# A change to a kernel

A Trainium2 kernel in Tile for eight cores. Each change is traced through the code before it is run; then its result is given, and at the end why.

## The inputs

From the reference program:

~~~python
kernel_name = 'mk_cond_resid_d1_seqx_r2_b8e4bc'
_drawn_inputs = setup_float32
def setup_float32(seed: int=0):
    np.random.seed(seed)
    _w = jnp.asarray
    def _rec_inputs():
        import jax
        import jax.numpy as jnp
        _rk = jax.random.key(0)
        x = 7.22e-05 + 1 * jax.random.normal(jax.random.fold_in(_rk, 1), (128, 128, 512), jnp.float32)
        _lenS = 128 - jax.random.randint(jax.random.fold_in(_rk, 7), (128,), 0, max(1, 128 // 4) + 1, jnp.int32)
        _lenS2 = 128 - jax.random.randint(jax.random.fold_in(_rk, 8), (128,), 0, max(1, 128 // 4) + 1, jnp.int32)
        cond_8 = jax.random.uniform(jax.random.fold_in(_rk, 11), (128, 8), jnp.float32, 0.0, 0.999837)
        return (x, cond_8)
    x, cond_8 = _rec_inputs()
    def _L0_cond_setup():
        import jax, jax.numpy as jnp
        import numpy as np
        key = jax.random.key(0)
        k1, k2, k3, k4, k5 = jax.random.split(key, 5)
        B, N, T, O, G = (32, 128, 512, 512, 8)
        x = jax.random.normal(k1, (B, N, T), dtype=jnp.float32)
        y = jax.random.uniform(k2, (B, G), dtype=jnp.float32)
        weight = jax.random.normal(k3, (G, O, T), dtype=jnp.float32) * (1.0 / np.sqrt(T))
        mask = jax.random.uniform(k4, (O, T), dtype=jnp.float32)
        bias = jax.random.normal(k5, (O,), dtype=jnp.float32)
        return {'x': x, 'y': y, 'weight': weight, 'mask': mask, 'bias': bias}
    _L0_cond_all = _L0_cond_setup()
    _L0_cond_in = {k: v for k, v in _L0_cond_all.items() if k in ('weight', 'mask', 'bias')}
    del _L0_cond_all
    return {'x': x, 'cond_8': cond_8, 'L0_cond_weight': _L0_cond_in['weight'], 'L0_cond_mask': _L0_cond_in['mask'], 'L0_cond_bias': _L0_cond_in['bias']}
def setup_float32(seed=0):
    import zlib
    import numpy as np
    out = dict(_drawn_inputs(seed))
    spreads = {}
    factors = {}
    for name, (base, spread) in spreads.items():
        noise = np.random.default_rng([zlib.crc32(name.encode()), seed]).standard_normal(out[name].shape)
        drawn = base * np.exp(spread * noise) if base else spread * noise
        out[name] = jnp.asarray(drawn.astype(out[name].dtype))
    for name, factor in factors.items():
        out[name] = (out[name] * factor).astype(out[name].dtype)
    return out
def setup_inputs():
    return {k: jnp.asarray(v).astype(jnp.bfloat16) for k, v in setup_float32(0).items()}
~~~

## The kernel

This version passes the check below.

~~~python
import numpy as np
import ml_dtypes
from concourse import mybir
from concourse.libnrt import get_dma_mask_from_physical
from concourse.replica_groups import CoreAddress, logical_to_physical_core_id
BF = mybir.dt.bfloat16
F32 = mybir.dt.float32
MULT = mybir.AluOpType.mult
ADD = mybir.AluOpType.add
PE, ACT, DVE, POOL, SP = (
    mybir.EngineType.PE,
    mybir.EngineType.Activation,
    mybir.EngineType.DVE,
    mybir.EngineType.Pool,
    mybir.EngineType.SP,
)
def input_shard_spec():
    return {
        "x": (("core_a", "core_b", "hbm"), None, None),
        "cond_8": (("core_a", "core_b", "hbm"), None),
    }
def _phys(arm, rank):
    return logical_to_physical_core_id(arm.logical - arm.logical % 8 + rank, arm.node_id_4)
def _consts():
    c = np.zeros((128, 144), np.float32)
    c[:, :128] = np.eye(128)
    for p in range(128):
        c[p, 128 + p // 8] = 1.0
    return c.astype(ml_dtypes.bfloat16)
def kernel(tc, ins, outs):
    nc = tc.nc
    x, y, w = ins["x"], ins["cond_8"], ins["L0_cond_weight"]
    mask, bias, out = ins["L0_cond_mask"], ins["L0_cond_bias"], outs[0]
    cdram = nc.inline_tensor(_consts(), name="consts")
    with (
        tc.sbuf_pool(name="keep", bufs=1) as keep,
        tc.sbuf_pool(name="wbp", bufs=5) as wbp,
        tc.psum_pool(name="pf", bufs=4) as pf,
        tc.psum_pool(name="po", bufs=3) as po,
        tc.psum_pool(name="pt", bufs=1) as pt,
    ):
        recv = keep.tile([128, 7, 8, 1024], BF, name="recv")
        cst = keep.tile([128, 144], BF, name="cst")
        ysb = keep.tile([16, 8], BF, name="ysb")
        brow = keep.tile([1, 512], BF, name="brow")
        ones = keep.tile([1, 128], BF, name="ones")
        yrep = keep.tile([16, 16, 8], BF, name="yrep")
        ybd = keep.tile([128, 16, 16], BF, name="ybd")
        bsb = keep.tile([128, 512], BF, name="bsb")
        xs = [[keep.tile([128, 4, 256], BF, name=f"x{u}{h}") for h in range(2)] for u in range(4)]
        xt = [keep.tile([128, 4, 4, 128], BF, name=f"xt{u}") for u in range(4)]
        wq = [keep.tile([128, 8, 512], BF, name=f"w{q}") for q in range(4)]
        mt = [keep.tile([128, 4, 128], BF, name=f"mt{q}") for q in range(4)]
        ident, delta = cst[:, :128], cst[:, 128:144]
        mraw = [keep.tile([128, 2, 512], BF, name=f"mr{h}") for h in range(2)]
        shared = [recv[:], wq[2][:], wq[3][:]]
        with (
            tc.manual_schedule(engines={PE, ACT, DVE, POOL, SP}),
            tc.collective(replica_groups=[list(range(8))], shared_outs=shared, sems=35) as cc,
        ):
            def load_x(u, b0=0, b1=4, queue=nc.sync, hs=(0, 1)):
                for h in hs:
                    queue.dma_start(
                        out=xs[u][h][:, b0:b1, :],
                        in_=x[4 * u + b0 : 4 * u + b1, :, 256 * h : 256 * h + 256].rearrange("b n o -> n b o"),
                    )
            def load_m(h, queue=nc.sync):
                queue.dma_start(
                    out=mraw[h][:], in_=mask[256 * h : 256 * h + 256, :].rearrange("(s p) t -> p s t", p=128)
                )
            def load_w(q, c0=0, c1=8, queue=nc.sync):
                queue.dma_start(
                    out=wq[q][:, c0:c1, :].rearrange("p c t -> p (c t)"),
                    in_=w[:, 128 * q : 128 * q + 128, :].rearrange("g (j c) t -> j g c t", c=8)[:, :, c0:c1, :]
                    .rearrange("j g c t -> j g (c t)"),
                )
            def push(arm, out_ap, in_ap, sem):
                root = _phys(arm, 0)
                cc.remote_dma(
                    out_ap,
                    in_ap,
                    remote_sem=sem,
                    pid=CoreAddress.from_physical(root).pnc,
                    routing_id=arm.pa.rid,
                    dma_engine_mask=get_dma_mask_from_physical(arm.pa.phys, root),
                )
            def engines(arm, rank):
                return bin(get_dma_mask_from_physical(_phys(arm, rank), _phys(arm, 0))).count("1")
            def weights():
                return wbp.tile([128, 4, 4, 128], BF, name="wb")
            def bank():
                return pf.tile([128, 512], F32, name="fp")
            nc.gpsimd.memset(ones[:], 1.0)
            load_w(0, 0, 4)
            nc.sync.dma_start(out=cst[:], in_=cdram[:])
            nc.sync.dma_start(out=ysb[:], in_=y[:])
            load_m(0)
            nc.sync.dma_start(out=brow[:], in_=bias[:].unsqueeze(0))
            load_x(0, 0, 2)
            load_w(0, 4, 8)
            load_w(1, 0, 6)
            load_w(1, 6, 8)
            load_x(0, 2, 4)
            load_x(1)
            load_x(2)
            load_x(3, hs=(0,))
            zero = weights()
            nc.vector.memset(zero[:, 0], 0.0)
            wp = bank()
            for _ in range(9):
                nc.tensor.matmul(
                    wp[:],
                    zero[:, 0, 0, :],
                    zero[:, 0].rearrange("p b o -> p (b o)"),
                    start=True,
                    stop=True,
                    skip_group_check=True,
                )
            yp = po.tile([128, 512], F32, name="op")
            nc.vector.tensor_copy(yrep[:], ysb[:].unsqueeze(1).to_broadcast([16, 16, 8]))
            nc.tensor.matmul(
                yp[:, :16], yrep[:].rearrange("b j g -> b (j g)"), ident[:16, :16], start=True, stop=True
            )
            nc.vector.tensor_tensor(
                out=ybd[:],
                in0=yp[:, :16].unsqueeze(2).to_broadcast([128, 16, 16]),
                in1=delta.unsqueeze(1).to_broadcast([128, 16, 16]),
                op=MULT,
            )
            def mask_t(h):
                p = pt.tile([128, 1024], BF, name="tp")
                for s in range(2):
                    for t in range(4):
                        nc.tensor.transpose(
                            p[:, (4 * s + t) * 128 : (4 * s + t) * 128 + 128],
                            mraw[h][:, s, 128 * t : 128 * t + 128],
                            ident,
                        )
                for s in range(2):
                    nc.scalar.copy(mt[2 * h + s][:].rearrange("p t o -> p (t o)"), p[:, 512 * s : 512 * s + 512])
            def mask_tail(s):
                p = po.tile([128, 512], F32, name="op")
                for t in range(4):
                    nc.tensor.matmul(
                        p[:, 128 * t : 128 * t + 128],
                        mraw[1][:, s, 128 * t : 128 * t + 128],
                        ident,
                        start=True,
                        stop=True,
                        skip_group_check=True,
                    )
                nc.scalar.copy(mt[2 + s][:].rearrange("p t o -> p (t o)"), p[:])
            def bias_rows():
                p = po.tile([128, 512], F32, name="op")
                nc.tensor.matmul(p[:], ones[:], brow[:], start=True, stop=True)
                nc.vector.tensor_copy(bsb[:], p[:])
            def x_t(u, pairs=(0, 1)):
                for pair in pairs:
                    p = pt.tile([128, 1024], BF, name="tp")
                    for t in range(4):
                        for bb in range(2):
                            nc.tensor.transpose(
                                p[:, (2 * t + bb) * 128 : (2 * t + bb) * 128 + 128],
                                xs[u][t // 2][:, 2 * pair + bb, 128 * (t % 2) : 128 * (t % 2) + 128],
                                ident,
                            )
                    nc.scalar.copy(
                        xt[u][:, :, 2 * pair : 2 * pair + 2, :],
                        p[:].rearrange("p (t b n) -> p t b n", t=4, b=2),
                    )
            def add_bias(u, h, b0=0, b1=4):
                nc.gpsimd.tensor_tensor(
                    out=xs[u][h][:, b0:b1, :],
                    in0=xs[u][h][:, b0:b1, :],
                    in1=bsb[:, 256 * h : 256 * h + 256].unsqueeze(1).to_broadcast([128, b1 - b0, 256]),
                    op=ADD,
                )
            def form_mm(p, u, q, t, c0=0, c1=8):
                pv = p[:].rearrange("p (b j c) -> p c b j", b=4, c=8)
                for c in range(c0, c1):
                    nc.tensor.matmul(
                        pv[:, c],
                        wq[q][:, c, 128 * t : 128 * t + 128],
                        ybd[:, 4 * u : 4 * u + 4, :],
                        start=True,
                        stop=True,
                        skip_group_check=True,
                    )
            def form_out(ps, wb, q, b0=0, b1=4, ts=(0, 1, 2, 3), copied=(1, 3)):
                def parts(t):
                    return (
                        wb[:, t, b0:b1, :],
                        ps[t][:].rearrange("p (b o) -> p b o", b=4)[:, b0:b1, :],
                        mt[q][:, t, :].unsqueeze(1).to_broadcast([128, b1 - b0, 128]),
                    )
                for t in [t for t in ts if t in copied]:
                    dst, src, _ = parts(t)
                    nc.scalar.copy(dst, src)
                for t in [t for t in ts if t not in copied]:
                    dst, src, msk = parts(t)
                    nc.vector.tensor_tensor(out=dst, in0=src, in1=msk, op=MULT)
            def form_end(wb, q, b0=0, b1=4, copied=(1, 3)):
                ts = slice(copied[0], copied[-1] + 1, copied[1] - copied[0])
                nc.vector.tensor_tensor(
                    out=wb[:, ts, b0:b1, :],
                    in0=wb[:, ts, b0:b1, :],
                    in1=mt[q][:, ts, :].unsqueeze(2).to_broadcast([128, len(copied), b1 - b0, 128]),
                    op=MULT,
                )
            def main_mm(u, q, wb, b0=0, b1=4):
                p = po.tile([128, 512], F32, name="op")
                for b in range(b0, b1):
                    for i, t in enumerate((0, 2, 1, 3)):
                        nc.tensor.matmul(
                            p[:, 128 * b : 128 * b + 128],
                            xt[u][:, t, b, :],
                            wb[:, t, b, :],
                            start=i == 0,
                            stop=i == 3,
                            skip_group_check=True,
                        )
                return p
            def main_out(p, u, q, b0=0, b1=4):
                h, s = q // 2, q % 2
                xv = xs[u][h][:, b0:b1, 128 * s : 128 * s + 128]
                pv = p[:].rearrange("p (b o) -> p b o", b=4)[:, b0:b1, :]
                nc.vector.tensor_tensor(out=xv, in0=pv, in1=xv, op=ADD)
            def main(u, q, wb, b0=0, b1=4):
                main_out(main_mm(u, q, wb, b0, b1), u, q, b0, b1)
            groups = [
                [[1], [2], [4], [5], [6], [3], [7]],
                [[1], [2, 4], [3, 5], [6, 7]],
                [[1], [4, 5], [2, 3], [6, 7]],
            ] + [[[1], [4, 5, 2, 3], [6, 7]]] * 6
            sems = iter(cc.sems)
            wsem = {3: next(sems), 4: next(sems)}
            gsem = [[next(sems) for _ in g] for g in groups]
            slots = {}
            def ship(u, h, b0=0, b1=4):
                i = len(slots)
                slots[i] = None
                k = 4 * h + u
                def slot(rank):
                    return recv[:, rank - 1, k, 256 * b0 : 256 * b1]
                for arm in tc.SwitchCoreId([POOL, SP], n=128):
                    rank = arm.logical % 8
                    if rank:
                        src = xs[u][h][:, b0:b1, :].rearrange("n b o -> n (b o)")
                        mine = [s for g, s in zip(groups[i], gsem[i]) if rank in g]
                        push(arm, slot(rank), src, mine[0])
                        flat = [wq[q][:].rearrange("p c t -> p (c t)") for q in range(4)]
                        if i in (3, 4) and rank == 1:
                            push(arm, flat[i - 1], flat[i - 1], wsem[i])
                        if i in (1, 2):
                            load_w(2, 4 * i - 4, 4 * i, queue=nc.gpsimd)
                        if i == 3:
                            load_w(3, queue=nc.gpsimd)
                    else:
                        if i == 0:
                            cc.wait_entry_barrier(synchronizes=shared)
                        if i in (3, 4):
                            cc.wait_inc(wsem[i], engines(arm, 1), acquire=[wq[i - 1][:]])
                        for g, s in zip(groups[i], gsem[i]):
                            cc.wait_inc(s, sum(engines(arm, r) for r in g), acquire=[slot(r) for r in g])
                        for r in [0] * (1 - h) + [r for g in groups[i] for r in g] + [0] * h:
                            first = 16 * r + 4 * u
                            nc.sync.dma_start(
                                out=out[first + b0 : first + b1, :, 256 * h : 256 * h + 256].rearrange("b n o -> n b o"),
                                in_=slot(r).rearrange("n (b o) -> n b o", o=256) if r else xs[u][h][:, b0:b1, :],
                            )
            def copied(u, h):
                return (1, 2, 3) if h else (1, 3)
            def form_start(u, q):
                wb = weights()
                ps = {t: bank() for t in (0, 1)}
                for t in (0, 1):
                    form_mm(ps[t], u, q, t)
                nc.scalar.copy(wb[:, 1].rearrange("p b o -> p (b o)"), ps[1][:])
                return wb, ps
            def form_finish(u, q, wb, ps, ts):
                ps.update({t: bank() for t in (2, 3)})
                for t in (2, 3):
                    form_mm(ps[t], u, q, t)
                form_out(ps, wb, q, ts=ts, copied=copied(u, q // 2))
                form_end(wb, q, copied=copied(u, q // 2))
            mask_t(0)
            wa, wc = weights(), weights()
            ps = [bank() for _ in range(4)]
            for t in range(4):
                form_mm(ps[t], 0, 0, t, 0, 4)
            bias_rows()
            x_t(0, (0,))
            add_bias(0, 0, 0, 2)
            for t in range(4):
                form_mm(ps[t], 0, 0, t, 4, 8)
            form_out(ps, wa, 0)
            wb = weights()
            ps1 = {t: po.tile([128, 512], F32, name="op") for t in (0, 1, 2)}
            ps1[3] = bank()
            for t in range(4):
                form_mm(ps1[t], 1, 0, t)
            form_out(ps1, wb, 0, ts=(0, 1))
            form_end(wa, 0)
            form_out(ps1, wb, 0, ts=(2, 3))
            ps = [bank() for _ in range(4)]
            for t in range(4):
                form_mm(ps[t], 0, 1, t, 0, 6)
            for t in range(4):
                form_mm(ps[t], 0, 1, t, 6, 8)
            form_out(ps, wc, 1, 0, 2)
            form_end(wc, 1, 0, 2)
            main(0, 0, wa, 0, 2)
            x_t(0, (1,))
            add_bias(0, 0, 2, 4)
            form_out(ps, wc, 1, 2, 4, ts=(0,))
            main(0, 1, wc, 0, 2)
            ship(0, 0, 0, 2)
            load_x(3, queue=nc.gpsimd, hs=(1,))
            form_out(ps, wc, 1, 2, 4, ts=(1, 2, 3))
            form_end(wc, 1, 2, 4)
            x_t(1, (0,))
            add_bias(1, 0, 0, 2)
            main(0, 0, wa, 2, 4)
            form_end(wb, 0)
            main(0, 1, wc, 2, 4)
            ship(0, 0, 2, 4)
            wb1, ps = form_start(1, 1)
            x_t(1, (1,))
            add_bias(1, 0, 2, 4)
            form_finish(1, 1, wb1, ps, (0, 2, 3))
            steps = [(u, h) for h in range(2) for u in range(4)][1:]
            for k, (u, h) in enumerate(steps):
                if k:
                    form_finish(u, 2 * h, wb, ps1, (0, 2, 3))
                    if not h:
                        x_t(u, (1,))
                        add_bias(u, 0, 2, 4)
                    wb1 = weights()
                    ps = [bank() for _ in range(4)]
                    for t in range(4):
                        form_mm(ps[t], u, 2 * h + 1, t)
                    form_out(ps, wb1, 2 * h + 1, copied=copied(u, h))
                    form_end(wb1, 2 * h + 1, copied=copied(u, h))
                if (u, h) == (3, 0):
                    mask_tail(0)
                main(u, 2 * h, wb)
                nxt = steps[k + 1] if k + 1 < len(steps) else None
                if 1 <= k <= 4:
                    add_bias(k - 1, 1)
                if nxt:
                    if not nxt[1]:
                        x_t(nxt[0], (0,))
                        add_bias(nxt[0], 0, 0, 2)
                    if k:
                        wb, ps1 = form_start(nxt[0], 2 * nxt[1])
                if (u, h) == (3, 0):
                    mask_tail(1)
                for b in (0, 2):
                    main(u, 2 * h + 1, wb1, b, b + 2)
                if not k:
                    wb, ps1 = form_start(nxt[0], 2 * nxt[1])
                ship(u, h)
                if not k:
                    load_m(1, queue=nc.gpsimd)
~~~

## The check

Each version is built for the chip and then run in the instruction-level simulator with its race detector on. The run must end, and the outputs must be finite and agree with the reference within bounds. A version can fail by a data race, a semaphore race, a deadlock, NaN or inf, wrong values, a read of memory that it has not written, or a refusal by the build. The simulator fills memory that was never written with NaN and refuses most reads of bytes that still belong to an earlier tile. Tile gives a tile its slot at its first write; tiles of one tag take their slots in the order in which the code first writes them, while other ready work may be reordered; a deadlock over slots is found when the kernel is built.

## Change 1, to the kernel above

~~~diff
--- before.py
+++ after.py
@@ -56,7 +56,7 @@
         shared = [recv[:], wq[2][:], wq[3][:]]
         with (
             tc.manual_schedule(engines={PE, ACT, DVE, POOL, SP}),
-            tc.collective(replica_groups=[list(range(8))], shared_outs=shared, sems=35) as cc,
+            tc.collective(replica_groups=[list(range(8))], shared_outs=shared, sems=36) as cc,
         ):
             def load_x(u, b0=0, b1=4, queue=nc.sync, hs=(0, 1)):
                 for h in hs:
@@ -231,9 +231,10 @@
                 [[1], [2], [4], [5], [6], [3], [7]],
                 [[1], [2, 4], [3, 5], [6, 7]],
                 [[1], [4, 5], [2, 3], [6, 7]],
-            ] + [[[1], [4, 5, 2, 3], [6, 7]]] * 6
+                [[1], [4, 5], [2, 3], [6, 7]],
+            ] + [[[1], [4, 5, 2, 3], [6, 7]]] * 5
             sems = iter(cc.sems)
-            wsem = {3: next(sems), 4: next(sems)}
+            wsem = {4: next(sems), 5: next(sems)}
             gsem = [[next(sems) for _ in g] for g in groups]
             slots = {}
             def ship(u, h, b0=0, b1=4):
@@ -249,8 +250,8 @@
                         mine = [s for g, s in zip(groups[i], gsem[i]) if rank in g]
                         push(arm, slot(rank), src, mine[0])
                         flat = [wq[q][:].rearrange("p c t -> p (c t)") for q in range(4)]
-                        if i in (3, 4) and rank == 1:
-                            push(arm, flat[i - 1], flat[i - 1], wsem[i])
+                        if i in (4, 5) and rank == 1:
+                            push(arm, flat[i - 2], flat[i - 2], wsem[i])
                         if i in (1, 2):
                             load_w(2, 4 * i - 4, 4 * i, queue=nc.gpsimd)
                         if i == 3:
@@ -258,8 +259,8 @@
                     else:
                         if i == 0:
                             cc.wait_entry_barrier(synchronizes=shared)
-                        if i in (3, 4):
-                            cc.wait_inc(wsem[i], engines(arm, 1), acquire=[wq[i - 1][:]])
+                        if i in (4, 5):
+                            cc.wait_inc(wsem[i], engines(arm, 1), acquire=[wq[i - 2][:]])
                         for g, s in zip(groups[i], gsem[i]):
                             cc.wait_inc(s, sum(engines(arm, r) for r in g), acquire=[slot(r) for r in g])
                         for r in [0] * (1 - h) + [r for g in groups[i] for r in g] + [0] * h:
~~~

### Trace

1. The diff, hunk by hunk.
- `sems=35` becomes `sems=36`: the size of the collective's semaphore pool.
- `groups`: a fourth explicit entry `[[1], [4, 5], [2, 3], [6, 7]]`, and the repeated tail goes from `* 6` to `* 5`. This touches `gsem[3]` and the waits of ship 3.
- `wsem` keys go from 3, 4 to 4, 5.
- Sender: `if i in (4, 5) and rank == 1` pushes `flat[i - 2]`, that is `wq[2]` at ship 4 and `wq[3]` at ship 5.
- Root: `if i in (4, 5)` waits on `wsem[i]` and acquires `wq[i - 2]`.

2. Semaphore count. Entries 0 to 3 take 7 + 4 + 4 + 4 = 19. Five tail entries take 3 each, 15. With two for `wsem` the total is 19 + 15 + 2 = 36, equal to `sems=36`. The old count was 2 + 7 + 4 + 4 + 18 = 35. `next(sems)` never runs dry, so this closes.

3. Number of ships. `ship(0, 0, 0, 2)` is i = 0 and `ship(0, 0, 2, 4)` is i = 1. `steps` drops (0,0) and leaves (1,0), (2,0), (3,0), (0,1), (1,1), (2,1), (3,1), giving i = 2 to 8. Nine ships meet 4 + 5 = 9 entries of `groups`, so `groups[8]` exists.

4. Regrouping of ship 3, which is (2,0). Each rank finds one entry: rank 1 in `[1]`, 4 and 5 in the second, 2 and 3 in the third, 6 and 7 in the last. The root waits for `sum(engines(arm, r) for r in g)` on each and acquires those slots. The reading loop `for g in groups[i] for r in g` covers the seven ranks once. Each semaphore has one wait for its full total, so splitting `[4, 5, 2, 3]` only makes the waits finer. This closes.

5. Indices of the weight pushes. At i = 4, `flat[2]` goes into `wq[2]` under `wsem[4]`; at i = 5, `flat[3]` goes into `wq[3]` under `wsem[5]`. The root acquires `wq[2]` and `wq[3]` at the same i. Key, buffer and count (`engines(arm, 1)`) agree on both sides.

6. Source on rank 1. `wq[2]` is loaded by `load_w(2, 4 * i - 4, 4 * i, queue=nc.gpsimd)` at i = 1 (columns 0:4) and i = 2 (columns 4:8). `wq[3]` is loaded whole at i = 3. The pushes at 4 and 5 come after those loads in the code, with the same tiles as operands, so Tile orders them. In the old version `wq[3]` went out at i = 4, also after its load. The source side closes.

7. Destination on the root: who writes `wq[2]` there, and before which read? The top of the kernel calls only `load_w(0, ...)` and `load_w(1, ...)`. The `load_w(2, ...)` and `load_w(3, ...)` lines are under `if rank:`. So on rank 0 the only writer of `wq[2]` is rank 1's push, and the only wait for it is `cc.wait_inc(wsem[i], engines(arm, 1), acquire=[wq[i - 2][:]])`, now inside ship 4.

8. The first read of `wq[2]`. The trips of the step loop are:
- k = 0, (1,0): ends with `form_start(2, 0)` and ship 2.
- k = 1, (2,0): `nxt` is (3,0), `form_start(3, 0)`, ship 3.
- k = 2, (3,0): `nxt` is (0,1), so `if k:` runs `form_start(0, 2)`; only afterwards come the main products of q = 1 and `ship(3, 0)`, which is i = 4.

`form_start(0, 2)` calls `form_mm(ps[t], 0, 2, t)` for t = 0, 1, whose stationary operand is `wq[q][:, c, 128 * t : 128 * t + 128]` with q = 2. Those sixteen matmuls are written before ship 4.

9. Could the scheduler still place the wait ahead of that read? In the old code the acquire of `wq[2]` was in ship 3, at the end of k = 1, before `form_start(0, 2)`; the read depended on it. Now the acquire comes after the read in program order, so the dependence between them is read first, then acquire. PE is listed in `manual_schedule`, and nothing in `form_start` names `wsem[4]`. The earlier `cc.wait_entry_barrier(synchronizes=shared)` at i = 0 synchronises entry; it delivers no weight bytes.

10. Could rank 1's push have landed in time regardless? Rank 1 issues it in its own ship 4, after pushing the (3,0) residual from `xs[3][0]`. That residual is written by `main_out` after the q = 1 products of k = 2, which on rank 1's PE come after its own `form_start(0, 2)`. The pushed tile is 128 × 4096 bf16, 1 MiB. The Trainium skill puts the fixed cost of a DMA at about 2 µs, before the bytes are counted. The root runs the same PE sequence and does not wait for that push. Its read therefore comes before the bytes, unless the root falls far behind rank 1, and no line makes it do so.

11. What the root reads. `wq[2]` is its own `keep` tile with `bufs=1` and its own name, and no earlier tile of that tag exists. No bytes have been written there on rank 0, so the simulator's fill is NaN. The matmuls put NaN × `ybd` sums into the banks of `ps[0]` and `ps[1]`, and `nc.scalar.copy(wb[:, 1]..., ps[1][:])` carries NaN into `wb`. `form_finish(0, 2, ...)` at k = 3 reads `wq[2]` again after the acquire in code, but the t = 0, 1 parts are already spoiled. `main(0, 2, wb)` sums over all four t, so the root's rows for u = 0, h = 1 become NaN.

12. The same question for `wq[3]`. Its wait is in ship 5, which ends k = 3, (0,1). In that trip `form_mm(ps[t], 0, 3, t)` runs for all four t before `ship(0, 1)`. This is a second read ahead of its only writer.

13. A second face of the same fault: rank 1's write into the root's `wq[2]` has no order after the root's PE reads, since the sender waits for nothing from the root after the entry barrier. That is an unordered read and remote write. In time the write comes after the read, so the race shows when the push lands, while the NaN is produced at the read itself.

14. Weighing. Counts, groups and index pairs all hold. The certain fault is that the weight waits moved one ship later while the first uses stayed: `form_start(0, 2)` comes before ship 4 and the q = 3 products of (0,1) before ship 5. The root multiplies memory never written, which appears first as NaN in PSUM and `wb`. The race between rank 1's push and those reads ranks second as the first report, and a refusal of the unwritten read itself third. Forecast: the version fails, with NaN on the way.

Verdict before the run: it produces NaN or inf (chance of passing: 3 in 100).

### Result

The version read memory that it had not written, or went out of bounds.

~~~text
concourse.bass_interp.WorkerFailure: Worker process crashed during simulation: 1 (exit code 1)
Worker 1 raised RuntimeError: Attempt to read data for sbuf tensor w2_131 (id: 28) accessed memory that's uninitialized
~~~

## Trying a fix

Step 8 found this, step 12 its twin in `wq[3]`: `w2_131` is `wq[2]`, read uninitialized by `form_start(0, 2)` before ship 4 declares its count. "Worker 1" names a process, likely the root's. Declaring both counts one ship earlier suffices; the later pushes can stay.

~~~diff
--- before.py
+++ after.py
@@ -260,6 +260,6 @@
                         if i == 0:
                             cc.wait_entry_barrier(synchronizes=shared)
-                        if i in (4, 5):
-                            cc.wait_inc(wsem[i], engines(arm, 1), acquire=[wq[i - 2][:]])
+                        if i in (3, 4):
+                            cc.wait_inc(wsem[i + 1], engines(arm, 1), acquire=[wq[i - 1][:]])
                         for g, s in zip(groups[i], gsem[i]):
                             cc.wait_inc(s, sum(engines(arm, r) for r in g), acquire=[slot(r) for r in g])
~~~

Here `wait_inc` holds no engine, so ship 3 can declare `wsem[4]` and ship 4 `wsem[5]` before the first reads of `wq[2]` and `wq[3]`; those reads then wait for the bytes. The root stalls until rank 1 pushes, and rank 1 waits for nothing from the root after entry, so no cycle arises. The total stays at 36 semaphores. The remaining risk is a rule on a declaration that stands in an earlier switch than its push. Chance of passing: 88 in 100.

The patched version passed the check.

The run confirms the patch on the simulator (it was not run on a chip). It cures the fault: the root's reads of `wq[2]` and `wq[3]` now wait for rank 1's bytes. Both later pushes, the regrouping and `sems=36` stay. Given up is the root's freedom to go past `form_start(0, 2)` before rank 1 reaches its own ship 4. Neither moved declaration was tested alone.

## Why change 1 failed

The deciding rule is the settled one on `cc.wait_inc`: here it holds no engine, and of this core's accesses to the `acquire=` buffers only the later ones in the code wait for the count. Before the change, ships 3 and 4 acquired `wq[2]` and `wq[3]`, each ahead of its first use on the root.

A chip would be harmed too (not run): nothing makes the root's PE wait for the bytes, so it would multiply whatever SBUF holds.

The trace in hindsight. Steps 7, 8 and 12 decided it. The forecast had the real cause but named its symptom wrongly. Step 11, "The matmuls put NaN × `ybd` sums into the banks", is false of the run, which stopped at the refused read before any NaN spread; so are its sentences that carry NaN into `wb` and into the root's rows. Step 13's "the NaN is produced at the read itself" and step 14's "appears first as NaN in PSUM and `wb`" are false for the same reason. Step 14 is also wrong to rank "a refusal of the unwritten read itself third"; it came first. The race of step 13 was not reported; in the patched version the acquires precede those reads, which wait for the push, so that pair is ordered.

To carry over. When a `cc.wait_inc` with `acquire=` moves to a later ship, check on the receiving core that every read that needs the arriving bytes still comes after it in the code, above all where the remote push is that buffer's only writer.
